# A change to a kernel

A Trainium2 kernel in raw Bass. Each change is traced through the code before it is run; then its result is given, and at the end why.

## The inputs

From the reference program:

~~~python
kernel_name = 'mk_adaln_attn_ffn_d1_seqx_r8_28af5c'
~~~

The reference program's inputs, by name, type and shape:

~~~text
x: float32 [16, 128, 128]
cond_1024: float32 [16, 128]
L0_cond_gate_w: float32 [384, 4]
L0_cond_gate_b: float32 [4]
L0_cond_time_w: float32 [128, 8]
L0_cond_time_b: float32 [8]
L0_cond_ew1: float32 [4, 128, 512]
L0_cond_eb1: float32 [4, 512]
L0_cond_ew2: float32 [4, 512, 128]
L0_cond_eb2: float32 [4, 128]
L0_cond_sw1: float32 [128, 512]
L0_cond_sb1: float32 [512]
L0_cond_sw2: float32 [512, 128]
L0_cond_sb2: float32 [128]
L0_attn_in_proj_w: float32 [772, 128]
L0_attn_conv_w: float32 [512, 4]
L0_attn_conv_b: float32 [512]
L0_attn_dt_bias: float32 [4]
L0_attn_A_log: float32 [4]
L0_attn_D: float32 [4]
L0_attn_norm_w: float32 [256]
L0_attn_out_proj_w: float32 [128, 256]
L0_cond2_weight_matrix: float32 [256, 128]
L0_cond2_W_proj: float32 [128, 128]
L0_cond2_b_proj: float32 [128]
L0_ffn_w1: float32 [512, 128]
L0_ffn_b1: float32 [512]
L0_ffn_w2: float32 [128, 512]
L0_ffn_b2: float32 [128]
~~~

## The kernel

This version passes the check below. Parts that the changes do not touch are left out, as marked.

~~~python
import concourse.bass as bass
from concourse import mybir
from contextlib import ExitStack
class Order:
    def __init__(self, eng, sem):
        self.eng, self.sem, self.count, self.turn, self.per = eng, sem, 0, None, 0
    def step(self, ins):
        self.count += 1
        ins.then_inc(self.sem, 1)
        return self.count
    def wait(self, mark=None):
        mark = self.count if mark is None else mark
        self.eng.wait_ge(self.sem, mark if self.turn is None else self.turn * self.per + mark)
    def link(self, ins):
        self.step(ins)
        self.wait()
# ... lines 17 to 20 left out
        self.turn, self.count = None, self.first + turns * self.per
class Stage:
# ... lines 23 to 27 left out
    def step(self, ins):
        self.n += 1
        ins.then_inc(self.sem, 1)
        return self.n
    def wait(self, mark=None):
        self.eng.wait_ge(self.sem, self.base + (self.n if mark is None else mark))
    def link(self, ins):
        self.step(ins)
        self.wait()
def build(nc, x, cond, gate_w, gate_b, time_w, time_b, ew1, eb1, ew2, eb2, sw1, sb1, sw2, sb2,
# ... lines 38 to 45 left out
    P = 128
    B, L, DM = x.shape
    E = gate_w.shape[1]
    H = sw1.shape[1]
    HC = H // P
    DI = out_w.shape[1]
    JI = DI // P
    NH = dt_bias.shape[0]
    HD = DI // NH
    CD = conv_w.shape[0]
    JC = CD // P
    KW = conv_w.shape[1]
    F = f_w1.shape[0]
    FC = F // P
    GB = 4
    NG = B // GB
    GT = GB * L
    L3 = L // 3
    EPS = 1e-5
    MAGIC = 1.5 * 2.0 ** 23
    K = 2
    U = GB * K
    XS, WS, CS, IS = 8.0, 1024.0, 8.0, 64.0
    ctx = ExitStack()
    with ctx:
        def sb(name, shape, dt=f32):
            return ctx.enter_context(nc.sbuf_tensor(name, shape, dt))
        def sem(name):
            return ctx.enter_context(nc.semaphore(name))
        bank = [ctx.enter_context(nc.psum_tensor(f"bank{i}", [P, 512], f32)) for i in range(8)]
# ... lines 76 to 91 left out
        C_SB1, C_CB, C_PB, C_NW, C_COND, C_END = 0, 4, 8, 9, 11, 27
# ... lines 93 to 96 left out
        in_nat = sb("in_nat", [P, 6, DM])
        in_nat_dt = sb("in_nat_dt", [NH, DM])
        TAP0 = DI + NH
        in_hi = sb("in_hi", [P, TAP0 + KW * CD], f16)
        in_lo = sb("in_lo", [P, TAP0 + KW * CD], f16)
        conv_w_sb = sb("conv_w_sb", [P, JC, KW])
# ... lines 103 to 105 left out
        D_all = sb("D_all", [P, NH])
        D_col = sb("D_col", [P, JI])
        out_nat = sb("out_nat", [P, DI])
        out_T = sb("out_T", [P, JI, DM])
        mix_sb = sb("mix_sb", [P, 2, P])
        proj_sb = sb("proj_sb", [P, P])
        w1_nat = sb("w1_nat", [P, FC, DM])
        w2_nat = sb("w2_nat", [P, F])
        w1_q = sb("w1_q", [P, FC, DM], bf16)
        w2_q = sb("w2_q", [P, F], bf16)
        w1_qT = sb("w1_qT", [P, F], bf16)
        w2_qT = sb("w2_qT", [P, FC, DM], bf16)
        b1_sb = sb("b1_sb", [P, F])
        b2_sb = sb("b2_sb", [P, DM])
        ident = sb("ident", [P, P])
        identb = sb("identb", [P, P], bf16)
        ident4 = sb("ident4", [P, NH, L])
        ones = sb("ones", [P, P])
# ... lines 124 to 152 left out
        hid_s = sb("hid_s", [P, HC, GT])
        pre = sb("pre", [P, 2, HC * L])
        hid = sb("hid", [P, 4, HC * L])
        dt_all = sb("dt_all", [P, B, NH])
        dA_all = sb("dA_all", [P, B, NH])
# ... lines 158 to 167 stand in the diff
        mixer = sb("mixer", [P, 2, NH * L])
        y_g = sb("y_g", [P, JI, GT])
        y_sq = sb("y_sq", [P, JI, GT])
        y_ms = sb("y_ms", [P, GB])
        y_r = sb("y_r", [P, GB])
        r_grp = sb("r_grp", [P, GB, DM])
# ... lines 174 to 182 stand in the diff
        wscale = sb("wscale", [P, 2])
        wtmp = ffn_work[:, 3, 1024:2048].rearrange("p (k n) -> p k n", k=2)
# ... lines 185 to 202 left out
        names = """bias_in down_s_in downs_in ident_ready
            shared_in experts_in rows_in gate_in in_in mix_in ffn_in out_sent
            v_order a_order p_order consts
            x_T_psum x_hi_ready x_lo_ready cols_psum cols_ready agg_psum agg_ready silu_ready gate_psum gl_ready
            prob_exp spread_ready sent_psum sent_ready gate_T_psum gate_T_ready slot_bias_psum slot_bias_ready
# ... lines 208 to 214 stand in the diff
            scan_done mix_ready y_psum y_g_ready y_sq_ready m_psum ss_psum ms_ready yr_ready
            r_grp_ready rT_psum rT_ready e_psum e_ready dA_grp_ready
# ... lines 217 to 219 left out
        x_in = [sem(f"x_in{g}") for g in range(NG)]
        ROWS = 5
# ... lines 222 to 228 stand in the diff
        @block.sync
        def _(sp):
# ... lines 231 to 233 left out
            sp.dma_start(up_nat[:, E, :], sw1).then_inc(s["shared_in"], 16)
            sp.dma_start(up_nat[:, 0:E, :], ew1.rearrange("e d h -> d e h")).then_inc(s["experts_in"], 16)
# ... lines 236 to 239 left out
            for dst, src in ((eb1_rows[:, :], eb1), (b2_rows[0:E, :], eb2),
                             (b2_rows[E:E + 1, :], sb2.rearrange("(c p) -> c p", p=P))):
                sp.dma_start(dst, src).then_inc(s["bias_in"], 16)
            for dst, src in ((in_nat[:, :, :], in_w[0:6 * P, :].rearrange("(c p) d -> p c d", p=P)),
                             (in_nat_dt[:, :], in_w[6 * P:6 * P + NH, :]),
                             (conv_w_sb[:, :, :], conv_w.rearrange("(c p) k -> p c k", p=P)),
                             (dt_bias_sb[:, :], dt_bias.partition_broadcast(P)),
                             (A_sb[:, :], A_log.partition_broadcast(P)),
# ... lines 248 to 255 stand in the diff
            sp.sem_inc(s["out_sent"], 16)
            with sp.Fori(0, NG) as g:
                sp.wait_ge(s["y_out_ready"], g + 2)
                sp.dma_start(out[bass.ds(g * GB, GB), :, :].rearrange("b t d -> t b d"),
                             y_out[:, :, :]).then_inc(s["out_sent"], 16)
            sp.wait_ge(s["out_sent"], 16 * (NG + 1))
        @block.gpsimd
        def _(pool):
# ... lines 264 to 267 left out
            pool.sem_inc(s["ident_ready"], 1)
            small = ((cond, C_COND), (sb1.rearrange("(c p) -> c p", p=P), C_SB1),
                     (conv_b.rearrange("(c p) -> c p", p=P), C_CB), (proj_b.rearrange("(c p) -> c p", p=P), C_PB),
                     (norm_w.rearrange("(c p) -> c p", p=P), C_NW))
# ... lines 272 to 277 stand in the diff
            order.step(pool.memset(ones[:, :], 1.0))
            order.step(pool.memset(minus_half[:, :], -0.5))
# ... lines 280 to 285 stand in the diff
            order.step(pool.affine_select(out=mask[:, 1:2], in_=mask[:, 1:2], compare_op=ALU.is_gt, fill=0.0,
                                          base=L3, pattern=[[0, 1]], channel_multiplier=-1))
# ... lines 288 to 291 left out
            order.wait()
            order.link(pool.tensor_tensor(mask[:, 1:2], mask[:, 1:2], part[:, :], ALU.add))
            pool.sem_inc(s["consts"], 1)
            order.step(pool.tensor_copy(identb[:, :], ident[:, :]))
            for h in range(NH):
# ... lines 297 to 307 stand in the diff
                    .then_inc(s["w_mask_T_ready"], 1)
            def residual(g):
# ... lines 310 to 323 stand in the diff
                pool.tensor_tensor(xD[:, :, :], xbc[:, 0:JI, :], D_col[:, :].unsqueeze(2).broadcast_to([P, JI, GT]),
# ... lines 325 to 354 left out
        def _(act):
            for dst, src in ((gate_w_sb[:, :, :], gate_w.rearrange("(j p) e -> p j e", p=P)),
# ... lines 357 to 359 left out
                act.dma_start(dst, src).then_inc(s["gate_in"], 16)
# ... lines 361 to 365 left out
            act.activation(cond_silu[:, :], col(C_COND, B), ACT.Silu).then_inc(s["silu_ready"], 1)
            act.wait_ge(s["shared_in"], 16)
            act.activation(up_hi[:, E * H:], up_nat[:, E, :], ACT.Copy, scale=WS).then_inc(s["up_hi_ready"], 1)
# ... lines 369 to 374 stand in the diff
                    .then_inc(s["up_hi_ready"], 1)
            act.sem_inc(s["gelu_done"], 2)
            act.sem_inc(s["y_s_copied"], 1)
            def shared_gelu(g, c):
                act.wait_ge(s["up_s_done"], g * HC + c + 1)
                act.activation(hid_s[:, c, :], bank[c % 3][:, :], ACT.Gelu_apprx_tanh, bias=col(C_SB1 + c),
                               scale=1.0 / (XS * WS)).then_inc(s["gelu_s_done"], 1)
# ... lines 382 to 385 left out
            def copy_shared(g, first):
# ... lines 387 to 390 left out
                act.copy(c_grp[:, :, :].rearrange("p b d -> p (b d)"), bank[3][:, :]).then_inc(s["y_s_copied"], 1)
            def first_parts(g):
# ... lines 393 to 398 stand in the diff
                if more:
                    act.wait_ge(s["down_s_done"], g + 1)
                    for c in range(HC):
# ... lines 402 to 407 stand in the diff
            for c in range(HC):
# ... lines 409 to 430 stand in the diff
            act.wait_ge(s["dt_w"], 1)
# ... lines 432 to 435 left out
            def silu_x(g, j):
                act.wait_ge(s["xbc_psum"], g * JC + j + 1)
# ... lines 438 to 442 left out
                act.activation(xbc[:, j, :], bank[j % 2][:, :], ACT.Silu, bias=col(C_CB + j),
                               scale=1.0 / (CS * IS)).then_inc(s["xbc_ready"], 1)
            def silu_z(g, j):
                act.wait_ge(s["z_psum"], g * JI + j + 1)
                act.wait_ge(s["y_g_ready"], (g + 1) * JI)
                act.activation(z_act[:, j, :], bank[j][:, :], ACT.Silu, scale=1.0 / (CS * IS)).then_inc(s["z_ready"], 1)
            def squares(g):
                for j in range(JI):
                    act.wait_ge(s["y_g_ready"], (g + 1) * JI + j + 1)
                    act.activation(y_sq[:, j, :], y_g[:, j, :], ACT.Square).then_inc(s["y_sq_ready"], 1)
# ... lines 453 to 458 stand in the diff
                    act.activation(sq_scr[:, b, 0:DM], e_all[:, bass.ds(g * GB + b, 1), :].rearrange("p b d -> p (b d)"),
                                   ACT.Square, accum_out=ssq[:, 0, b:b + 1]).then_inc(s["ssq1"], 1)
            def copy_q1_T(g):
                act.wait_ge(s["q1T_psum"], g + 1)
                act.copy(q1_T[:, :], bank[7][:, 0:GT // 2].bitcast(bf16)).then_inc(s["q1T_ready"], 1)
            def gelu(g, b):
                act.wait_ge(s["h_pre_ready"], g * GB + b + 1)
                act.activation(h_act[:, b, :], h_pre[:, b, :], ACT.Gelu).then_inc(s["h_act_ready"], 1)
            def squares_2(g, b):
                act.wait_ge(s["h_act_ready"], g * GB + b + 1)
                act.activation(sq_scr[:, b, :], h_act[:, b, :], ACT.Square,
                               accum_out=ssq[:, 1, b:b + 1]).then_inc(s["ssq2"], 1)
            def copy_q2_T(g, b):
                act.wait_ge(s["q2T_psum"], g * GB + b + 1)
                act.copy(q2_T[:, b, :], bank[5 + b % 2][:, 0:F // 2].bitcast(bf16)).then_inc(s["q2T_ready"], 1)
            def act_turn(i, proj=True, ssm=True, ffn=True):
# ... lines 475 to 500 left out
                if ssm:
                    copy_r_T(i)
# ... lines 503 to 508 stand in the diff
            with act.Fori(1, NG - 1) as i:
                act_turn(i)
            act_turn(NG - 1, proj=False)
            act_turn(NG, proj=False, ssm=False)
        @block.vector
# ... lines 514 to 519 stand in the diff
                v.scalar_tensor_tensor(out=x_lo[:, at], in0=bank[g][:, :], scalar=XS, in1=x_hi[:, at],
                                       op0=ALU.mult, op1=ALU.subtract).then_inc(s["x_lo_ready"], 1)
# ... lines 522 to 525 left out
            order.wait()
# ... lines 527 to 531 left out
            dve.sem_inc(s["agg_ready"], 1)
# ... lines 533 to 573 left out
            for k in range(K):
                ins = v.tensor_tensor(w_tok[:, :, :].rearrange("p (b k) e -> p b k e", k=K)[:, :, k, :],
# ... lines 576 to 578 left out
            order.wait()
            dve.sem_inc(s["sent_ready"], 1)
# ... lines 581 to 585 left out
            order.wait()
            dve.sem_inc(s["gate_T_ready"], 1)
            def up_second(e, n):
                dve.wait_ge(s["up_hi_ready"], n)
                v.scalar_tensor_tensor(out=up_lo[:, e * H:(e + 1) * H], in0=up_nat[:, e, :], scalar=WS,
# ... lines 591 to 601 stand in the diff
                dve.wait_ge(s["up_done"], g * U + u + 1)
                dve.wait_ge(s["gelu_done"], g * U + u + 1)
                bias = slot_bias[:, :, :, :].rearrange("p b k c -> p (b k) c")[:, bass.ds(g * U + u, 1), :]
                v.scalar_tensor_tensor(out=pre[:, u % 2, :].rearrange("p (c t) -> p c t", t=L),
# ... lines 606 to 608 left out
                                       op0=ALU.mult, op1=ALU.add).then_inc(s["pre_done"], 1)
            def add_slots(g):
# ... lines 611 to 613 left out
                for k in range(K):
                    for b in range(GB):
                        if k:
                            dve.wait_ge(s["v_order"], v0 + g * GB + b + 1)
                        w = w_slot[:, bass.ds(g * GB + b, 1), k]
                        ins = v.scalar_tensor_tensor(out=c_grp[:, b, :], in0=bank[4 + k][:, b * DM:(b + 1) * DM],
                                                     scalar=w, in1=c_grp[:, b, :], op0=ALU.mult, op1=ALU.add)
                        ins.then_inc(s["y_added"] if k else s["v_order"], 1)
            def second_parts(g):
                dve.wait_ge(s["c_hi_ready"], g + 1)
# ... lines 624 to 629 stand in the diff
                if more:
# ... lines 631 to 649 stand in the diff
                                        in1=dt_bias_sb[:, :].unsqueeze(1).broadcast_to([P, B, NH]),
                                        op0=ALU.mult, op1=ALU.add))
# ... lines 652 to 654 left out
            v.scalar_tensor_tensor(out=dt_t[0][:, :], in0=dts, scalar=2.0, in1=raw,
                                   op0=ALU.mult, op1=ALU.subtract).then_inc(s["dt_in"], 1)
            dve.wait_ge(s["dt_exp"], 2)
            v.tensor_scalar(dt_t[2][:, :], dt_t[1][:, :], 1.0, None, ALU.add).then_inc(s["dt_w"], 1)
# ... lines 659 to 662 left out
            link(v.tensor_tensor(dt_t[3][:, :], dt_t[3][:, :], dt_t[1][:, :], ALU.subtract))
# ... lines 664 to 714 stand in the diff
                    dtb = dt_all[:, bass.ds(g * GB + 2 * m, 2), :].rearrange("p b h -> p (b h)")
                    v.tensor_tensor(x_dt[:, 2 * m:2 * m + 2, :].rearrange("p b (h q) -> p (b h) q", q=HD),
                                    bank[2 + m][:, :].rearrange("p (m q) -> p m q", q=HD),
# ... lines 718 to 724 stand in the diff
                                     data1=ident4[:, :, :].rearrange("p h t -> p (h t)"), initial=0.0,
                                     op0=ALU.mult, op1=ALU.add).then_inc(s["scan_done"], 1)
# ... lines 727 to 736 left out
            def gate_y(g):
# ... lines 738 to 743 left out
                for j in range(JI):
                    own_b.wait(j + 1)
# ... lines 746 to 751 left out
            def add_residual(g):
                dve.wait_ge(s["yr_ready"], g + 1)
                dve.wait_ge(s["res_b2_ready"], g + 1)
                for b in range(GB):
                    v.scalar_tensor_tensor(out=r_grp[:, b, :], in0=bank[4][:, b * DM:(b + 1) * DM],
# ... lines 757 to 765 stand in the diff
                own_c.step(v.tensor_reduce(amax[:, 0, :], e_all[:, bass.ds(g * GB, GB), :], AX.X, ALU.max,
# ... lines 767 to 809 left out
            def output(g):
# ... lines 811 to 813 left out
                for b in range(GB):
                    ins = v.scalar_tensor_tensor(out=y_out[:, b, :], in0=bank[7][:, b * DM:(b + 1) * DM],
# ... lines 816 to 819 left out
            def vector_turn(i, ssm=True, ffn=True):
                if ffn:
# ... lines 822 to 828 stand in the diff
                if ffn:
# ... lines 830 to 849 left out
                if ssm:
                    add_residual(i)
# ... lines 852 to 859 stand in the diff
            with dve.Fori(1, NG) as i:
# ... lines 861 to 863 left out
        def _(pe):
            mm, tr = pe.matmul, pe.transpose
# ... lines 866 to 872 left out
            tr(bank[6][:, 0:C_END], rows[:, :], ident[0:C_END, 0:C_END]).then_inc(s["cols_psum"], 1)
            pe.wait_ge(s["silu_ready"], 1)
            pe.wait_ge(s["gate_in"], 64)
            mm(bank[7][0:B, 16:16 + 2 * E], cond_silu[:, :], time_w_sb[:, :], start=True, stop=True)
            pe.wait_ge(s["agg_ready"], 1)
# ... lines 878 to 883 stand in the diff
                return mm(dst, w_lo, m_hi, start=False, stop=True)
            def shared_up(g, c, first=False):
# ... lines 886 to 890 left out
                at = bass.ds(g * GT, GT)
                three(bank[c % 3][:, :], up_hi[:, w], up_lo[:, w], x_hi[:, at], x_lo[:, at])\
                    .then_inc(s["up_s_done"], 1)
            def shared_down(g):
# ... lines 895 to 897 left out
                for b in range(GB):
                    dst = bank[3][:, b * DM:(b + 1) * DM]
# ... lines 900 to 904 left out
            def slot_up(g, u, e_at):
# ... lines 906 to 909 left out
                at = bass.ds(g * GT + u // K * L, L)
# ... lines 911 to 942 left out
            tr(bank[6][0:E + 1, 128:256], mask[:, :], ident[:, :]).then_inc(s["gate_T_psum"], 1)
            pe.wait_ge(s["gate_T_ready"], 1)
            pe.wait_ge(s["bias_in"], 48)
            for c in range(HC):
# ... lines 947 to 952 stand in the diff
            for c in range(HC):
                shared_up(0, c, True)
            pe.wait_ge(s["sent_ready"], 1)
            pe.wait_ge(s["up_lo_ready"], E + 1)
# ... lines 957 to 965 stand in the diff
                    slot_up(g, u, e_at[u])
# ... lines 967 to 973 left out
                if more:
                    shared_up(g + 1, 2)
                    shared_up(g + 1, 3)
# ... lines 977 to 1005 stand in the diff
                at = slice(b * L, (b + 1) * L)
# ... lines 1007 to 1033 stand in the diff
                else:
                    pe.wait_ge(s["xbc_ready"], g * JC + j - 1)
                dst = bank[j % 2][:, :].rearrange("p (b t) -> p b t", t=L)
# ... lines 1037 to 1043 stand in the diff
                    ins = mm(dst[:, :, to], in_lo[:, w], hi[:, :, of], start=False, stop=(k == KW - 1))
                ins.then_inc(s["xbc_psum"], 1)
            def z_proj(g, j):
                pe.wait_ge(s["xbc_ready"], g * JC + 2 + j + 1)
                w, at = slice(j * P, (j + 1) * P), bass.ds(g * GT, GT)
                three(bank[j][:, :], in_hi[:, w], in_lo[:, w], c_hi[:, at], c_lo[:, at]).then_inc(s["z_psum"], 1)
            def transpose_x(g):
                pe.wait_ge(s["xbc_ready"], g * JC + JI)
                pe.wait_ge(s["e_ready"], g + 1)
# ... lines 1053 to 1058 left out
            def c_dot_b(g):
                pe.wait_ge(s["xbc_ready"], (g + 1) * JC)
                for b in range(GB):
                    ins = mm(bank[4][:, b * L:(b + 1) * L], xbc[:, JI, b * L:(b + 1) * L],
# ... lines 1063 to 1076 stand in the diff
                pe.wait_ge(s["mix_ready"], g * GB + b + 1)
                pe.wait_ge(s["x_dt_ready"], g * 2 + 2)
                for h in range(NH):
                    lo = h % 2 * HD
# ... lines 1081 to 1083 left out
            def out_proj(g):
                pe.wait_ge(s["y_g_ready"], (g + 2) * JI)
# ... lines 1086 to 1089 left out
            def sum_squares(g):
                pe.wait_ge(s["y_sq_ready"], (g + 1) * JI)
# ... lines 1092 to 1096 left out
            def transpose_r(g):
                pe.wait_ge(s["r_grp_ready"], (g + 1) * GB)
                for b in range(GB):
                    ins = tr(bank[2][:, b * L:(b + 1) * L], r_grp[:, b, :], ident[:, :])
                ins.then_inc(s["rT_psum"], 1)
# ... lines 1102 to 1109 stand in the diff
                pe.wait_ge(s["y_out_ready"], g + 1)
                for b in range(GB):
# ... lines 1112 to 1135 left out
            def tensor_turn(i, proj=True, ssm=True, ffn=True):
# ... lines 1137 to 1182 left out
                    mix_product(i)
                if ffn:
# ... lines 1185 to 1192 stand in the diff
            tensor_turn(NG - 1, proj=False)
            tensor_turn(NG, proj=False, ssm=False)
# ... lines 1195 to 1215 left out
~~~

## The check

Each version is built for the chip and then run in the instruction-level simulator with its race detector on. The run must end, and the outputs must be finite and agree with the reference within bounds. A version can fail by a data race, a semaphore race, a deadlock, NaN or inf, wrong values, a read of memory that it has not written, or a refusal by the build. The simulator fills memory that was never written with NaN and refuses most reads of bytes that still belong to an earlier tile.

## Change 1, to the kernel above

~~~diff
--- before.py
+++ after.py
@@ -158,10 +158,10 @@
         dt_t = [sb(f"dt_t{i}", [P, B * NH]) for i in range(4)]
         dA_rest = sb("dA_rest", [P, 2, B * NH])
         dA_parts = sb("dA_parts", [P, 3, B * NH], bf16)
-        dA_grp = sb("dA_grp", [P, 3, GB * NH], bf16)
         ffn_work = sb("ffn_work", [P, 4, 2048])
         z_act = sb("z_act", [P, JI, GT])
         xD = sb("xD", [P, JI, GT])
+        in_tap = xD[:, 0, :].rearrange("p (c d) -> p c d", d=DM)
         xbc = sb("xbc", [P, JC, GT])
         x_dt = sb("x_dt", [P, GB, DI])
         decay = sb("decay", [P, 2, NH * L])
@@ -174,9 +174,9 @@
         r_T = sb("r_T", [P, GT])
         u_T = sb("u_T", [P, B])
         uw = sb("uw", [B, P])
-        e_bias = hid_s[:, :, :].rearrange("p c (b d) -> p (c b) d", d=P)
+        uw_rest = sb("uw_rest", [B, 2, P])
+        uw_parts = sb("uw_parts", [P, 3, P], bf16)
         e_all = up_nat[:, 0:E, :].rearrange("p e (b d) -> p (e b) d", d=DM)
-        in_taps = ffn_work[:, 0, :].rearrange("p (k n) -> p k n", k=KW)
         wabs = ffn_work[:, 3, 0:1024].rearrange("p (k n) -> p k n", k=2)
         wsum = sb("wsum", [P, 2])
         wmean = sb("wmean", [P, 2])
@@ -208,7 +208,7 @@
             w_slot_ready w_mask_T_ready up_hi_ready up_lo_ready
             up_s_done up_done pre_done gelu_s_done gelu_done down_s_done down_done y_s_copied y_added
             c_T_psum c_hi_ready c_lo_ready res_ready dt_psum
-            in_psum in_hi_ready in_ready out_psum out_ready D_col_ready in_taps_ready u_psum u_ready uw_psum uw_ready eb_psum eb_ready
+            in_psum in_hi_ready in_ready out_psum out_ready in_tap_ready u_psum u_ready uw_psum uw_ready eb_psum eb_ready
             abs_done sum_psum wmean_ready w_q_ready w_qT_psum w_qT_ready
             dt_in dt_exp dt_w dt_ln dt_mul
             z_psum z_ready xbc_psum xbc_ready xD_ready res_b2_ready v_b v_c dA_ready xs_T_psum x_dt_ready g_psum bc_psum
@@ -222,7 +222,7 @@
         def col(c, n=1):
             return cols[:, c:c + n]
         def in_part(k):
-            return slice(TAP0 + (k - 1) * CD, TAP0 + k * CD) if k else slice(0, TAP0)
+            return slice(0, TAP0) if k is None else bass.ds(TAP0 + k * CD, CD)
         def grp(t, g):
             return t[:, bass.ds(g * GB, GB), :].rearrange("p b d -> p (b d)")
         block = ctx.enter_context(nc.Block())
@@ -248,8 +248,6 @@
                              (D_all[:, :], D.partition_broadcast(P)),
                              (out_nat[:, :], out_w)):
                 sp.dma_start(dst, src).then_inc(s["in_in"], 16)
-            for dst, src in ((mix_sb[:, :, :], mix_w.rearrange("(k p) c -> p k c", p=P)), (proj_sb[:, :], proj_w)):
-                sp.dma_start(dst, src).then_inc(s["mix_in"], 16)
             for dst, src in ((w1_nat[:, :, :], f_w1.rearrange("(c p) d -> p c d", p=P)), (w2_nat[:, :], f_w2),
                              (b1_sb[:, :], f_b1.partition_broadcast(P)), (b2_sb[:, :], f_b2.partition_broadcast(P))):
                 sp.dma_start(dst, src).then_inc(s["ffn_in"], 16)
@@ -272,6 +270,8 @@
             for src, c in small:
                 pool.dma_start(rows[c:c + src.shape[0], :], src).then_inc(s["rows_in"], 16)
             assert len(small) == ROWS
+            for dst, src in ((mix_sb[:, :, :], mix_w.rearrange("(k p) c -> p k c", p=P)), (proj_sb[:, :], proj_w)):
+                pool.dma_start(dst, src).then_inc(s["mix_in"], 16)
             order.step(pool.memset(mask[:, :], 1.0))
             order.step(pool.memset(part[:, :], 1.0))
             order.step(pool.memset(lower[:, :, :], 1.0))
@@ -280,6 +280,7 @@
             for e in range(E):
                 order.step(pool.memset(number[:, :, e:e + 1], float(e)))
             order.step(pool.memset(w_all[:, :], 1.0))
+            order.step(pool.memset(uw_parts[:, :, :], 0.0))
             order.wait()
             order.step(pool.affine_select(out=part[:, :], in_=part[:, :], compare_op=ALU.is_ge, fill=0.0,
                                           base=-2 * L3, pattern=[[0, 1]], channel_multiplier=1))
@@ -297,11 +298,6 @@
                 order.step(pool.tensor_copy(ident4[:, h, :], ident[:, :]))
             order.wait()
             pool.sem_inc(s["consts"], 1)
-            pool.wait_ge(s["in_in"], 16 * 7)
-            for k in range(KW):
-                pool.tensor_tensor(in_taps[:, k, :].rearrange("p (c d) -> p c d", d=DM), in_nat[:, JI:, :],
-                                   conv_w_sb[:, :, KW - 1 - k:KW - k].broadcast_to([P, JC, DM]), ALU.mult)\
-                    .then_inc(s["in_taps_ready"], 1)
             def bias_weights(g):
                 pool.tensor_tensor(w_mask_T[:, :, :], w_T[:, bass.ds(g * GB, GB)].unsqueeze(2).broadcast_to([E + 1, GB, L]),
                                    mask_T[:, :].unsqueeze(1).broadcast_to([E + 1, GB, L]), ALU.mult)\
@@ -310,14 +306,29 @@
                 pool.wait_ge(s["y_added"], (g + 2) * GB)
                 pool.tensor_tensor(grp(res, g), c_grp[:, :, :].rearrange("p b d -> p (b d)"), grp(x_tok, g), ALU.add)\
                     .then_inc(s["res_ready"], 1)
+            def times_tap(k):
+                pool.tensor_tensor(in_tap[:, :, :], in_nat[:, JI:, :],
+                                   conv_w_sb[:, :, bass.ds(k, 1)].broadcast_to([P, JC, DM]), ALU.mult)\
+                    .then_inc(s["in_tap_ready"], 1)
             pool.wait_ge(s["gate_T_ready"], 1)
             bias_weights(0)
+            pool.wait_ge(s["in_in"], 16 * 7)
+            times_tap(0)
+            pool.wait_ge(s["wmean_ready"], 1)
+            for k, (nat, q) in enumerate(((w1_nat[:, :, :].rearrange("p c d -> p (c d)"),
+                                           w1_q[:, :, :].rearrange("p c d -> p (c d)")),
+                                          (w2_nat[:, :], w2_q[:, :]))):
+                order.link(pool.tensor_scalar(wtmp[:, k, :], nat, wscale[:, k:k + 1], MAGIC, ALU.mult, ALU.add))
+                order.link(pool.tensor_scalar(wtmp[:, k, :], wtmp[:, k, :], MAGIC, 1.0, ALU.subtract, ALU.min))
+                pool.tensor_scalar(q, wtmp[:, k, :], -1.0, None, ALU.max).then_inc(s["w_q_ready"], 1)
             with pool.Fori(0, NG - 1) as g:
                 pool.wait_ge(s["down_s_done"], g + 1)
                 bias_weights(g + 1)
                 residual(g)
+                pool.wait_ge(s["in_psum"], g + 2)
+                times_tap(g + 1)
             residual(NG - 1)
-            pool.wait_ge(s["D_col_ready"], 1)
+            pool.wait_ge(s["out_ready"], 1)
             def times_D(g):
                 pool.wait_ge(s["xbc_ready"], g * JC + JI)
                 pool.wait_ge(s["y_g_ready"], (g + 1) * JI)
@@ -369,6 +380,8 @@
             act.wait_ge(s["gl_ready"], 1)
             act.activation(prob[:, :], gl[:, :], ACT.Exp, bias=gmax[:, 0:1], accum_out=gsum[:, 0:1])\
                 .then_inc(s["prob_exp"], 1)
+            act.wait_ge(s["u_psum"], 1)
+            act.activation(u_T[:, :], bank[3][:, 0:B], ACT.Gelu, bias=col(C_PB)).then_inc(s["u_ready"], 1)
             act.wait_ge(s["experts_in"], 16)
             for e in range(E):
                 act.activation(up_hi[:, e * H:(e + 1) * H], up_nat[:, e, :], ACT.Copy, scale=WS)\
@@ -393,6 +406,11 @@
                 act.wait_ge(s["c_T_psum"], g + 1)
                 act.activation(c_hi[:, bass.ds(g * GT, GT)], bank[6][:, :], ACT.Copy, scale=CS)\
                     .then_inc(s["c_hi_ready"], 1)
+            def in_first(k, n):
+                act.wait_ge(s["in_psum"], n)
+                at = in_part(k)
+                act.activation(in_hi[:, at], bank[7][:, 0:TAP0 if k is None else CD], ACT.Copy, scale=IS)\
+                    .then_inc(s["in_hi_ready"], 1)
             def act_group(g, more):
                 for u in range(2, U):
                     slot_gelu(g, u)
@@ -402,6 +420,7 @@
                         shared_gelu(g + 1, c)
                     slot_gelu(g + 1, 0)
                     slot_gelu(g + 1, 1)
+                in_first(g, g + 2)
                 first_parts(g)
                 if more:
                     copy_shared(g + 1, False)
@@ -409,22 +428,18 @@
                 shared_gelu(0, c)
             slot_gelu(0, 0)
             slot_gelu(0, 1)
+            in_first(None, 1)
+            act.wait_ge(s["ffn_in"], 64)
+            act.activation(wabs[:, 0, :], w1_nat[:, :, :].rearrange("p c d -> p (c d)"), ACT.Abs,
+                           accum_out=wsum[:, 0:1]).then_inc(s["abs_done"], 1)
+            act.activation(wabs[:, 1, :], w2_nat[:, :], ACT.Abs, accum_out=wsum[:, 1:2]).then_inc(s["abs_done"], 1)
             copy_shared(0, True)
             with act.Fori(0, NG - 1) as g:
                 act_group(g, True)
             act_group(NG - 1, False)
-            act.wait_ge(s["in_in"], 16 * 7)
-            for k in range(KW + 1):
-                act.wait_ge(s["in_psum"], k + 1)
-                at = in_part(k)
-                act.activation(in_hi[:, at], bank[k % 2][:, 0:at.stop - at.start], ACT.Copy, scale=IS)\
-                    .then_inc(s["in_hi_ready"], 1)
-            act.wait_ge(s["u_psum"], 1)
-            act.activation(u_T[:, :], bank[3][:, 0:B], ACT.Gelu, bias=col(C_PB)).then_inc(s["u_ready"], 1)
-            act.wait_ge(s["ffn_in"], 64)
-            act.activation(wabs[:, 0, :], w1_nat[:, :, :].rearrange("p c d -> p (c d)"), ACT.Abs,
-                           accum_out=wsum[:, 0:1]).then_inc(s["abs_done"], 1)
-            act.activation(wabs[:, 1, :], w2_nat[:, :], ACT.Abs, accum_out=wsum[:, 1:2]).then_inc(s["abs_done"], 1)
+            for k, dst in enumerate((w1_qT[:, :], w2_qT[:, :, :].rearrange("p c d -> p (c d)"))):
+                act.wait_ge(s["w_qT_psum"], k + 1)
+                act.copy(dst, bank[6 - k][:, 0:256].bitcast(bf16)).then_inc(s["w_qT_ready"], 1)
             act.activation(A_pos[:, :], A_sb[:, :], ACT.Exp).then_inc(s["dt_exp"], 1)
             act.wait_ge(s["dt_in"], 1)
             act.activation(dt_t[1][:, :], dt_t[0][:, :], ACT.Exp, scale=-1.0).then_inc(s["dt_exp"], 1)
@@ -453,6 +468,9 @@
             def copy_r_T(g):
                 act.wait_ge(s["rT_psum"], g + 1)
                 act.copy(r_T[:, :], bank[2][:, :]).then_inc(s["rT_ready"], 1)
+            def copy_e(g):
+                act.wait_ge(s["e_psum"], g + 1)
+                act.copy(grp(e_all, g), bank[3][:, :]).then_inc(s["e_ready"], 1)
             def squares_1(g):
                 act.wait_ge(s["e_ready"], g + 2)
                 for b in range(GB):
@@ -503,6 +521,9 @@
                 if ffn:
                     copy_q2_T(i - 1, 2)
                     copy_q2_T(i - 1, 3)
+                if ssm:
+                    copy_e(i)
+            act.sem_inc(s["e_ready"], 1)
             act.sem_inc(s["z_ready"], JI)
             act_turn(-1, ssm=False, ffn=False)
             act_turn(0, ffn=False)
@@ -514,6 +535,12 @@
         def _(dve):
             order = Order(dve, s["v_order"])
             v, link = nc.vector, order.link
+            def exact_parts(whole, rest, parts, n):
+                for k in range(3):
+                    link(v.tensor_copy(parts[0:n, k, :], whole))
+                    if k < 2:
+                        link(v.tensor_tensor(rest[0:n, k, :], whole, parts[0:n, k, :], ALU.subtract))
+                        whole = rest[0:n, k, :]
             for g in range(NG):
                 dve.wait_ge(s["x_hi_ready"], g + 1)
                 at = slice(g * GT, (g + 1) * GT)
@@ -591,11 +618,16 @@
                                        in1=up_hi[:, e * H:(e + 1) * H], op0=ALU.mult, op1=ALU.subtract)\
                     .then_inc(s["up_lo_ready"], 1)
             up_second(E, 1)
+            dve.wait_ge(s["uw_psum"], 1)
+            link(v.tensor_copy(uw[:, :], bank[3][0:B, 0:P]))
+            dve.sem_inc(s["uw_ready"], 1)
+            exact_parts(uw[:, :], uw_rest, uw_parts, B)
             for e in range(E):
                 up_second(e, e + 2)
             dve.wait_ge(s["slot_bias_psum"], 1)
             link(v.tensor_copy(slot_bias[:, :, :, :].rearrange("p b k c -> p c k b"),
                                bank[7][:, 0:HC * K * B].rearrange("p (c k b) -> p c k b", k=K, b=B)))
+            dve.sem_inc(s["slot_bias_ready"], 1)
             dve.sem_inc(s["c_lo_ready"], 1)
             dve.sem_inc(s["y_added"], GB)
             def slot_pre(g, u):
@@ -624,6 +656,11 @@
                 v.scalar_tensor_tensor(out=c_lo[:, bass.ds(g * GT, GT)], in0=bank[6][:, :], scalar=CS,
                                        in1=c_hi[:, bass.ds(g * GT, GT)], op0=ALU.mult, op1=ALU.subtract)\
                     .then_inc(s["c_lo_ready"], 1)
+            def in_second(k, n):
+                dve.wait_ge(s["in_hi_ready"], n)
+                at = in_part(k)
+                v.scalar_tensor_tensor(out=in_lo[:, at], in0=bank[7][:, 0:TAP0 if k is None else CD], scalar=IS,
+                                       in1=in_hi[:, at], op0=ALU.mult, op1=ALU.subtract).then_inc(s["in_ready"], 1)
             def vector_group(g, more):
                 for u in range(2, U):
                     slot_pre(g, u)
@@ -631,19 +668,28 @@
                     slot_pre(g + 1, 0)
                     slot_pre(g + 1, 1)
                 add_slots(g)
+                in_second(g, g + 2)
                 second_parts(g)
-            v0 = order.count
             slot_pre(0, 0)
             slot_pre(0, 1)
+            in_second(None, 1)
+            dve.wait_ge(s["out_psum"], 1)
+            for j in range(JI):
+                order.step(v.tensor_scalar(out_T[:, j, :], bank[6][:, j * P:(j + 1) * P], col(C_NW + j), None, ALU.mult))
+            for h in range(NH):
+                lo = h % 2 * HD
+                order.step(v.tensor_copy(D_col[lo:lo + HD, h // 2:h // 2 + 1], D_all[lo:lo + HD, h:h + 1]))
+            order.wait()
+            dve.sem_inc(s["out_ready"], 1)
+            dve.wait_ge(s["sum_psum"], 1)
+            link(v.tensor_scalar(wmean[:, :], bank[7][:, 0:2], 1.0 / (F * DM), 1e-5, ALU.mult, ALU.max))
+            link(v.reciprocal(wscale[:, :], wmean[:, :]))
+            dve.sem_inc(s["wmean_ready"], 1)
+            v0 = order.count
             with dve.Fori(0, NG - 1) as g:
                 vector_group(g, True)
             vector_group(NG - 1, False)
             order.count += NG * GB
-            for k in range(KW + 1):
-                dve.wait_ge(s["in_hi_ready"], k + 1)
-                at = in_part(k)
-                v.scalar_tensor_tensor(out=in_lo[:, at], in0=bank[k % 2][:, 0:at.stop - at.start], scalar=IS,
-                                       in1=in_hi[:, at], op0=ALU.mult, op1=ALU.subtract).then_inc(s["in_ready"], 1)
             dve.wait_ge(s["dt_psum"], 1)
             link(v.scalar_tensor_tensor(out=dt_raw[:, :, :], in0=bank[7][:, 0:B * NH].rearrange("p (b h) -> p b h", h=NH),
                                         scalar=1.0 / (CS * IS),
@@ -664,51 +710,14 @@
             link(v.tensor_tensor(dts, dts, dt_t[3][:, :], ALU.add))
             v.tensor_tensor(dt_t[0][:, :].rearrange("p (b h) -> p b h", h=NH), dt_all[:, :, :],
                             A_pos[:, :].unsqueeze(1).broadcast_to([P, B, NH]), ALU.mult).then_inc(s["dt_mul"], 1)
-            dve.wait_ge(s["out_psum"], 1)
-            for j in range(JI):
-                v.tensor_scalar(out_T[:, j, :], bank[2][:, j * P:(j + 1) * P], col(C_NW + j), None, ALU.mult)\
-                    .then_inc(s["out_ready"], 1)
-            for h in range(NH):
-                lo = h % 2 * HD
-                order.step(v.tensor_copy(D_col[lo:lo + HD, h // 2:h // 2 + 1], D_all[lo:lo + HD, h:h + 1]))
-            order.wait()
-            dve.sem_inc(s["D_col_ready"], 1)
-            dve.wait_ge(s["uw_psum"], 1)
-            v.tensor_copy(uw[:, :], bank[4][0:B, 0:P]).then_inc(s["uw_ready"], 1)
-            for g in range(NG):
-                dve.wait_ge(s["eb_psum"], g + 1)
-                v.tensor_copy(e_bias[:, g * GB:(g + 1) * GB, :].rearrange("p b c -> p (b c)"), bank[g][:, :])\
-                    .then_inc(s["eb_ready"], 1)
-            dve.wait_ge(s["sum_psum"], 1)
-            link(v.tensor_scalar(wmean[:, :], bank[5][:, 0:2], 1.0 / (F * DM), 1e-5, ALU.mult, ALU.max))
-            link(v.reciprocal(wscale[:, :], wmean[:, :]))
-            for k, (nat, q) in enumerate(((w1_nat[:, :, :].rearrange("p c d -> p (c d)"),
-                                           w1_q[:, :, :].rearrange("p c d -> p (c d)")),
-                                          (w2_nat[:, :], w2_q[:, :]))):
-                link(v.tensor_scalar(wtmp[:, k, :], nat, wscale[:, k:k + 1], MAGIC, ALU.mult, ALU.add))
-                link(v.tensor_scalar(wtmp[:, k, :], wtmp[:, k, :], MAGIC, 1.0, ALU.subtract, ALU.min))
-                v.tensor_scalar(q, wtmp[:, k, :], -1.0, None, ALU.max).then_inc(s["w_q_ready"], 1)
-            for k, dst in enumerate((w1_qT[:, :], w2_qT[:, :, :].rearrange("p c d -> p (c d)"))):
-                dve.wait_ge(s["w_qT_psum"], k + 1)
-                v.tensor_copy(dst, bank[6 - k][:, 0:256].bitcast(bf16)).then_inc(s["w_qT_ready"], 1)
             dve.wait_ge(s["dt_exp"], 3)
             link(v.memset(dA_all[0:1, :, :], 0.0))
-            rest = dA_all[:, :, :].rearrange("p b h -> p (b h)")
-            for k in range(3):
-                link(v.tensor_copy(dA_parts[:, k, :], rest))
-                if k < 2:
-                    link(v.tensor_tensor(dA_rest[:, k, :], rest, dA_parts[:, k, :], ALU.subtract))
-                    rest = dA_rest[:, k, :]
-            dve.wait_ge(s["eb_ready"], NG)
+            exact_parts(dA_all[:, :, :].rearrange("p b h -> p (b h)"), dA_rest, dA_parts, P)
+            dve.sem_inc(s["dA_ready"], 1)
             own_b = Stage(dve, s["v_b"], JI)
             own_c = Stage(dve, s["v_c"], 1 + 5 + GB + GB + 5 + GB)
-            dve.sem_inc(s["e_ready"], 1)
             dve.sem_inc(s["y_g_ready"], JI)
             dve.sem_inc(s["y_out_ready"], 1)
-            def group_decays(g):
-                dve.wait_ge(s["bc_psum"], g * GB + GB)
-                v.tensor_copy(dA_grp[:, :, :], dA_parts[:, :, bass.ds(g * GB * NH, GB * NH)])\
-                    .then_inc(s["dA_grp_ready"], 1)
             def x_times_dt(g):
                 for m in range(2):
                     dve.wait_ge(s["xs_T_psum"], g * 2 + 2 + m + 1)
@@ -718,7 +727,7 @@
                                     dtb.unsqueeze(2).broadcast_to([P, 2 * NH, HD]),
                                     ALU.mult).then_inc(s["x_dt_ready"], 1)
             def scan(g, b):
-                dve.wait_ge(s["bc_psum"], g * GB + GB + b + 1)
+                dve.wait_ge(s["bc_psum"], g * GB + b + 1)
                 if b >= 2:
                     dve.wait_ge(s["mix_ready"], g * GB + b - 1)
                 v.tensor_tensor_scan(out=decay[:, b % 2, :], data0=bank[5 + b % 2][:, :],
@@ -757,9 +766,6 @@
                                            scalar=y_r[:, b:b + 1],
                                            in1=res[:, bass.ds(g * GB + b, 1), :].rearrange("p b d -> p (b d)"),
                                            op0=ALU.mult, op1=ALU.add).then_inc(s["r_grp_ready"], 1)
-            def mixed(g):
-                dve.wait_ge(s["e_psum"], g + 1)
-                v.tensor_tensor(grp(e_all, g), bank[3][:, :], grp(e_bias, g), ALU.add).then_inc(s["e_ready"], 1)
             def largest_1(g):
                 own_c.group(g)
                 dve.wait_ge(s["e_ready"], g + 2)
@@ -822,7 +828,6 @@
                     largest_1(i - 1)
                     mean_squares(i - 1, 0)
                 if ssm:
-                    group_decays(i)
                     x_times_dt(i)
                     scan(i, 0)
                     mix(i, 0)
@@ -852,8 +857,6 @@
                 if ffn:
                     scales(i - 1, 1)
                     round_2(i - 1)
-                if ssm:
-                    mixed(i)
                 if ffn:
                     output(i - 1)
             vector_turn(0, ffn=False)
@@ -878,6 +881,8 @@
             for j in range(3):
                 ins = mm(bank[7][0:B, 32:32 + E], agg[:, j, :], gate_w_sb[:, j, :], start=(j == 0), stop=(j == 2))
             ins.then_inc(s["gate_psum"], 1)
+            pe.wait_ge(s["mix_in"], 32)
+            mm(bank[3][:, 0:B], proj_sb[:, :], col(C_COND, B), start=True, stop=True).then_inc(s["u_psum"], 1)
             def three(dst, w_hi, w_lo, m_hi, m_lo):
                 mm(dst, w_hi, m_hi, start=True, stop=False)
                 mm(dst, w_hi, m_lo, start=False, stop=False)
@@ -947,6 +952,8 @@
                 ins = mm(bank[7][:, c * K * B:(c + 1) * K * B], eb1_rows[:, c * P:(c + 1) * P],
                          pick_T[:, :, :].rearrange("e k b -> e (k b)"), start=True, stop=True)
             ins.then_inc(s["slot_bias_psum"], 1)
+            pe.wait_ge(s["u_ready"], 1)
+            mm(bank[3][0:B, 0:P], u_T[:, :], mix_sb[:, 0, :], start=True, stop=True).then_inc(s["uw_psum"], 1)
             pe.sem_inc(s["down_done"], 4)
             pe.wait_ge(s["x_lo_ready"], NG)
             pe.wait_ge(s["up_lo_ready"], 1)
@@ -957,9 +964,29 @@
             e_at = slot_experts(0, K)
             slot_up(0, 0, e_at[0])
             slot_up(0, 1, e_at[1])
+            pe.wait_ge(s["in_in"], 16 * 7)
+            pe.wait_ge(s["slot_bias_ready"], 1)
+            for j in range(JI):
+                tr(bank[7][:, j * P:(j + 1) * P], in_nat[:, j, :], ident[:, :])
+            tr(bank[7][:, DI:DI + NH], in_nat_dt[:, :], ident[0:NH, 0:NH]).then_inc(s["in_psum"], 1)
+            for j in range(JI):
+                ins = tr(bank[6][:, j * P:(j + 1) * P], out_nat[:, j * P:(j + 1) * P], ident[:, :])
+            ins.then_inc(s["out_psum"], 1)
+            pe.wait_ge(s["uw_ready"], 1)
             pe.wait_ge(s["down_s_in"], 16)
             shared_down(0)
+            pe.wait_ge(s["in_ready"], 1)
+            pe.wait_ge(s["abs_done"], 2)
+            mm(bank[7][:, 0:2], ones[:, :], wsum[:, :], start=True, stop=True).then_inc(s["sum_psum"], 1)
+            pe.wait_ge(s["out_ready"], 1)
+            pe.wait_ge(s["wmean_ready"], 1)
             pe.wait_ge(s["downs_in"], 16)
+            def transpose_tap(g):
+                pe.wait_ge(s["in_tap_ready"], g + 1)
+                pe.wait_ge(s["in_ready"], g + 1)
+                for c in range(JC):
+                    ins = tr(bank[7][:, c * P:(c + 1) * P], in_tap[:, c, :], ident[:, :])
+                ins.then_inc(s["in_psum"], 1)
             def tensor_group(g, more):
                 e_at = slot_experts(g * U, U)
                 for u in range(2, U):
@@ -977,29 +1004,13 @@
                     e_next = slot_experts((g + 1) * U, K)
                     slot_up(g + 1, 0, e_next[0])
                     slot_up(g + 1, 1, e_next[1])
+                transpose_tap(g)
                 transpose_c(g)
                 if more:
                     shared_down(g + 1)
             with pe.Fori(0, NG - 1) as g:
                 tensor_group(g, True)
             tensor_group(NG - 1, False)
-            pe.wait_ge(s["in_in"], 16 * 7)
-            for j in range(JI):
-                tr(bank[0][:, j * P:(j + 1) * P], in_nat[:, j, :], ident[:, :])
-            tr(bank[0][:, DI:DI + NH], in_nat_dt[:, :], ident[0:NH, 0:NH]).then_inc(s["in_psum"], 1)
-            pe.wait_ge(s["in_taps_ready"], KW)
-            for k in range(1, KW + 1):
-                if k >= 2:
-                    pe.wait_ge(s["in_ready"], k - 1)
-                for c in range(JC):
-                    ins = tr(bank[k % 2][:, c * P:(c + 1) * P], in_taps[:, k - 1, c * P:(c + 1) * P], ident[:, :])
-                ins.then_inc(s["in_psum"], 1)
-            for j in range(JI):
-                ins = tr(bank[2][:, j * P:(j + 1) * P], out_nat[:, j * P:(j + 1) * P], ident[:, :])
-            ins.then_inc(s["out_psum"], 1)
-            pe.wait_ge(s["mix_in"], 32)
-            mm(bank[3][:, 0:B], proj_sb[:, :], col(C_COND, B), start=True, stop=True).then_inc(s["u_psum"], 1)
-            pe.wait_ge(s["u_ready"], 1)
             pe.wait_ge(s["in_ready"], KW + 1)
             pe.wait_ge(s["c_lo_ready"], NG + 1)
             for b in range(B):
@@ -1007,27 +1018,12 @@
                 w = slice(DI, DI + NH)
                 ins = three(bank[7][:, b * NH:(b + 1) * NH], c_hi[:, at], c_lo[:, at], in_hi[:, w], in_lo[:, w])
             ins.then_inc(s["dt_psum"], 1)
-            mm(bank[4][0:B, 0:P], u_T[:, :], mix_sb[:, 0, :], start=True, stop=True).then_inc(s["uw_psum"], 1)
-            pe.wait_ge(s["abs_done"], 2)
-            mm(bank[5][:, 0:2], ones[:, :], wsum[:, :], start=True, stop=True).then_inc(s["sum_psum"], 1)
-            pe.wait_ge(s["uw_ready"], 1)
-            for g in range(NG):
-                if g == 2:
-                    pe.wait_ge(s["out_ready"], JI)
-                for b in range(GB):
-                    bb = g * GB + b
-                    ins = mm(bank[g][:, b * P:(b + 1) * P], ident[0:B, bb:bb + 1].broadcast_to([B, P]), uw[:, :],
-                             start=True, stop=True)
-                ins.then_inc(s["eb_psum"], 1)
             for k, (q, bk) in enumerate(((w1_q, 6), (w2_q, 5))):
                 pe.wait_ge(s["w_q_ready"], k + 1)
                 for c in range(FC):
                     src = q[:, c, :] if k == 0 else q[:, c * P:(c + 1) * P]
                     ins = tr(bank[bk][:, c * P // 2:(c + 1) * P // 2].bitcast(bf16), src, identb[:, :])
                 ins.then_inc(s["w_qT_psum"], 1)
-            pe.wait_ge(s["w_qT_ready"], 2)
-            pe.wait_ge(s["eb_ready"], NG)
-            pe.wait_ge(s["dt_in"], 1)
             def conv_proj(g, j):
                 if j < 2:
                     pe.wait_ge(s["z_ready"], g * JI + j + 1)
@@ -1037,7 +1033,8 @@
                 hi = c_hi[:, bass.ds(g * GT, GT)].rearrange("p (b t) -> p b t", t=L)
                 lo = c_lo[:, bass.ds(g * GT, GT)].rearrange("p (b t) -> p b t", t=L)
                 for k in range(KW):
-                    w = slice(TAP0 + k * CD + j * P, TAP0 + k * CD + (j + 1) * P)
+                    w0 = TAP0 + (KW - 1 - k) * CD + j * P
+                    w = slice(w0, w0 + P)
                     to, of = slice(k, L), slice(0, L - k)
                     mm(dst[:, :, to], in_hi[:, w], hi[:, :, of], start=(k == 0), stop=False)
                     mm(dst[:, :, to], in_hi[:, w], lo[:, :, of], start=False, stop=False)
@@ -1063,14 +1060,12 @@
                              xbc[:, JI + 1, b * L:(b + 1) * L], start=True, stop=True)
                 ins.then_inc(s["g_psum"], 1)
             def spread_decays(g, b):
-                if b == 0:
-                    pe.wait_ge(s["dA_grp_ready"], g + 1)
                 if b >= 2:
                     pe.wait_ge(s["scan_done"], g * GB + b - 1)
                 for h in range(NH):
                     for k in range(3):
                         ins = mm(bank[5 + b % 2][:, h * L:(h + 1) * L],
-                                 dA_grp[:, k, b * NH + h:b * NH + h + 1].broadcast_to([P, P]), identb[:, :],
+                                 dA_parts[:, k, bass.ds((g * GB + b) * NH + h, 1)].broadcast_to([P, P]), identb[:, :],
                                  start=(k == 0), stop=(k == 2))
                 ins.then_inc(s["bc_psum"], 1)
             def heads(g, b):
@@ -1102,8 +1097,11 @@
             def mix_product(g):
                 pe.wait_ge(s["rT_ready"], g + 1)
                 for b in range(GB):
-                    ins = mm(bank[3][:, b * P:(b + 1) * P], r_T[:, b * L:(b + 1) * L], mix_sb[:, 1, :],
-                             start=True, stop=True)
+                    dst = bank[3][:, b * P:(b + 1) * P]
+                    for k in range(3):
+                        mm(dst, identb[:, bass.ds(g * GB + b, 1)].broadcast_to([P, P]), uw_parts[:, k, :],
+                           start=(k == 0), stop=False)
+                    ins = mm(dst, r_T[:, b * L:(b + 1) * L], mix_sb[:, 1, :], start=False, stop=True)
                 ins.then_inc(s["e_psum"], 1)
             def transpose_q1(g):
                 pe.wait_ge(s["q1_ready"], g + 1)
@@ -1185,8 +1183,9 @@
                     ffn_down(i - 1)
             pe.sem_inc(s["xs_T_psum"], 2)
             pe.sem_inc(s["g_psum"], 1)
-            pe.sem_inc(s["bc_psum"], GB)
             tensor_turn(-1, ssm=False, ffn=False)
+            pe.wait_ge(s["dA_ready"], 1)
+            pe.wait_ge(s["w_qT_ready"], 2)
             tensor_turn(0, ffn=False)
             with pe.Fori(1, NG - 1) as i:
                 tensor_turn(i)
~~~

### Trace

1. Inventory, in diff order.
- Buffers: `dA_grp` goes. `in_tap` aliases `xD[:, 0, :]`. `e_bias` (on `hid_s`) and `in_taps` (on `ffn_work` row 0) go. `uw_rest` and `uw_parts` are new.
- Names: `in_tap_ready` replaces `D_col_ready in_taps_ready`. `in_part(None)` covers 0:TAP0; `in_part(k)` is a dynamic slice.
- DMA: the `mix_in` loads move from SP to the Pool queue.
- Pool: memset of `uw_parts`, `times_tap`, weight quantising, wait on `out_ready` 1.
- ACT: `u_T` early, `in_first` per group, abs early, `w_qT` copies, `copy_e`, and the `e_ready` pre-increment.
- DVE: `exact_parts`, uw copy, `slot_bias_ready`, `in_second`, `out_T`, `D_col`, `wmean` early, `v0` later. `group_decays`, `mixed` and the eb copies go.
- PE: u and uw in bank 3, in-transposes and the sum in bank 7, out-transposes in bank 6, `transpose_tap`, tap order in `conv_proj`, decays straight from `dA_parts`, uw folded into `mix_product`, new waits before turn 0.

2. Shapes. `C_COND, C_END = 11, 27` gives B=16, so NG=4. `in_nat` has 6 chunks and `in_nat[:, JI:, :]` must match JC; with JI=2, JC=4, CD=512, GT=512. `in_tap` is 4x128=512, one row of `xD`. Four groups must supply KW taps, since PE waits for `in_ready` KW+1. The final value is 1+NG=5, which fits KW=4. The old `in_taps` (2048 = KW x 512) fixes KW's value at 4.

3. Do taps and weights still pair? Formerly block k held `conv_w[KW-1-k]` and was read at k. Now block g holds `conv_w[g]`, and the read is at `(KW - 1 - k) * CD`. Same product.

4. The single `in_tap` buffer. `times_tap(0)` raises `in_tap_ready` to 1. `transpose_tap(0)` waits for 1 and raises `in_psum` to 2. In the Pool loop with g=0, `pool.wait_ge(s["in_psum"], g + 2)` waits for 2, then writes tap 1. At g=2 it waits for 4 and writes tap 3; `transpose_tap(3)` needs 4. The later `times_D` write to `xD` needs `xbc_ready`, which follows PE's `in_ready` 5, so every tap transpose is finished.

5. Bank 7. The slot-bias read ends before `slot_bias_ready`, which PE awaits before the in-transposes. ACT reads at `in_psum` 1, DVE at `in_hi_ready` 1, and PE writes the sum after `in_ready` 1. DVE's read precedes `wmean_ready`, awaited before the loop. Then `transpose_tap(g)` waits for `in_ready` g+1: at g=0 that is 1, at g=3 it is 4. ACT and DVE never read together, since DVE waits for ACT's completion. The bank of `slot_up` is in omitted lines and cannot be tested.

6. Bank 6. Out-transposes are read by DVE at `out_psum`. PE waits for `out_ready` 1 before any `transpose_c`. `D_all` and `out_nat` are covered because PE awaited all seven `in_in` loads (112). ACT lost its own `in_in` wait before `A_sb`, but its `in_psum` wait carries the same fact.

7. Bank 3. Is it still holding transposed x of group 3 when u is written? DVE's loop reads `bank[g]` after `x_hi_ready` g+1, so ACT's read is covered. PE has waited for `agg_ready`, raised after an `order.wait()` on DVE ops queued behind the x_lo reads. The Trainium skill describes the VectorE queue as strict FIFO, with the next op held until the pipe empties, so a later op's completion follows those reads. Next, u is read before `u_ready`, awaited by the uw product; uw is copied before `uw_ready`, awaited before `shared_down(0)`. This is the thinnest ordering so far, but it holds.

8. Could the prologue cycle? PE needs `uw_ready`; DVE gives it after `up_second(E, 1)` and `uw_psum`, which PE issued already. PE needs `slot_bias_ready`, which needs ACT's expert conversions; ACT gets there after `u_psum`, early on PE. `abs_done` comes before ACT's `copy_shared(0, True)`, so ACT is not waiting for PE's group work. DVE then gives `out_ready` and `wmean_ready`. Pool's quantising needs only `wmean_ready`; `bias_weights(1)` comes after it. The chain advances.

9. Inside group g: PE runs `transpose_tap(g)` before `transpose_c(g)`; ACT `in_first(g)` before `first_parts(g)`; DVE `in_second(g)` after `add_slots(g)`. All follow the same order. Last group: `in_psum` 5, `in_hi_ready` 5, `in_ready` 5.

10. `v0`. New `order.step` calls now lie before `v0 = order.count`. In the loop only the k=0 products raise `v_order`, four per group, so `v0 + g * GB + b + 1` is exact, and `order.count += NG * GB` restores the count. The closure reads `v0` only when `add_slots` is called, after assignment.

11. Weight quantising on Pool. The first two steps for each weight are linked; `wtmp` is disjoint from `wabs`. PE awaits `w_q_ready`, which also covers `identb`. ACT copies banks 6 and 5, and PE awaits `w_qT_ready` 2 before turn 0 uses those banks. Earlier readers: bank 6 by `c_lo_ready` NG+1, bank 5 by DVE order before it. Hidden aliases of `ffn_work` in the expert phase cannot be checked.

12. Removed waits on PE. `dt_in` protected bank 7's dt values; turn -1 is projection only, and `dA_ready`, awaited before turn 0, follows that read. `eb_ready` guarded reads that no longer exist.

13. Decays. The pre-increment of GB is gone, and `scan` now waits for `g * GB + b + 1`: g=0,b=0 is 1; g=3,b=3 is 16. Does removing the `dA_grp_ready` wait expose bank 5 or 6? For g≥1, PE's `heads(g-1, 3)` waited for `mix_ready` of b=3, hence after scans 2 and 3 on DVE. ACT's q2T reads in those banks precede `q2T_ready`; PE's wait on it is not printed, though `ffn_down` must consume that data. `dA_parts` is constant after `dA_ready`, so it has no overwrite hazard.

14. `mix_product`. Rows 0:16 of `uw_parts` come from `exact_parts`, and rows 16:128 from Pool's memset. That memset is awaited before `consts`, and PE's transpose of `mask` leads to DVE's gate work before the overwrite. The identity column selects row g*GB+b. Three bf16 parts rebuild fp32 closely. Each b opens with start=True and closes before the next opens, so bits cleared in the bank harm no open sum.

15. `e_ready`. ACT now makes the pre-increment and all copies. `transpose_x(g)` waits for g+1, so group g-1's bank 3 read is done; `largest_1` waits for g+2. ACT takes `copy_e` after `copy_r_T`, which feeds `mix_product`, so no cycle. `e_all` lies over `up_nat`, whose DVE readers finished before the group loop.

16. Space grows by 1024+768-96=1696 bytes per partition; the total cannot be formed. Operands are legal: Pool touches only SBUF, and dynamic bf16 columns start on a 2-byte boundary.

17. No fault is found. The riskiest new access is the u product in bank 3, closed by `pe.wait_ge(s["agg_ready"], 1)` with DVE's in-order queue; next is bank 5 without the group wait, closed by `mix_ready`. Remaining doubt lies in omitted bank choices and aliases. The forecast is a pass.

Verdict before the run: it passes the check (chance of passing: 79 in 100).

### Result

The version passed the check.

## Why change 1 passed

A near version failed with a data race:

~~~text
PsumBankConflict: PSUM bank conflict (core 0): PE WRITE(bank7) and the earlier DVE READ(bank7) both use PSUM bank 7, partitions 0-31, and nothing orders them: the earlier instruction is DVE instruction #61 and engine PE is only synchronized with DVE instructions through #60.
Prior Instruction I-780 : DVE TensorCopy wait:S[slot_bias_psum]>=1 out=[dt.float32@slot_bias_set:[[128, 128], [1, 4], [4, 2], [8, 16]]] in=[dt.float32@bank7_set:[[512, 128], [1, 128]]]  update:S[v_order]++1
[cut]
~~~

From that version to this one:

~~~diff
--- before.py
+++ after.py
@@ -628,4 +628,5 @@
             link(v.tensor_copy(slot_bias[:, :, :, :].rearrange("p b k c -> p c k b"),
                                bank[7][:, 0:HC * K * B].rearrange("p (c k b) -> p c k b", k=K, b=B)))
+            dve.sem_inc(s["slot_bias_ready"], 1)
             dve.sem_inc(s["c_lo_ready"], 1)
             dve.sem_inc(s["y_added"], GB)
@@ -965,4 +966,5 @@
             slot_up(0, 1, e_at[1])
             pe.wait_ge(s["in_in"], 16 * 7)
+            pe.wait_ge(s["slot_bias_ready"], 1)
             for j in range(JI):
                 tr(bank[7][:, j * P:(j + 1) * P], in_nat[:, j, :], ident[:, :])
~~~

The place most easily broken is PSUM bank 7 in the prologue. The change moves the input transposes up, so PE writes `tr(bank[7][:, j * P:(j + 1) * P], in_nat[:, j, :], ident[:, :])` soon after the slot-bias products, which DVE still has to copy out of the same bank. PE's own `slot_bias_psum` increment says only that the products are written, not that they were read.

The line that keeps it right is `pe.wait_ge(s["slot_bias_ready"], 1)`, fed by `dve.sem_inc(s["slot_bias_ready"], 1)`. That increment stands behind `link(v.tensor_copy(slot_bias...))`, and `link` waits for the copy's completion on `v_order`, so the increment cannot run ahead of the read.

The near version lacks exactly these two lines. Its message names the pair: a PE write of bank 7 against the earlier DVE TensorCopy that waits for `slot_bias_psum`, DVE instruction #61, with PE synchronized only through #60. The deciding rule is in the message and in the skill's PSUM page: two engines on one bank and quadrant need an order, whatever the columns. In the kernel before the change there was no `in_first`: ACT's loop over the input parts read `bank[k % 2]`, the input transposes went to banks 0 and 1, and the next printed bank 7 write, the dt product, came after `pe.wait_ge(s["c_lo_ready"], NG + 1)`, whose first increment follows the same copy.

On a chip. No chip run of this version is shown, and a pass in the simulator leaves that open.

The trace in hindsight. The forecast was right. Step 5 decided it: "The slot-bias read ends before `slot_bias_ready`, which PE awaits before the in-transposes" is the pair in the near version's message. Step 16's "1024+768-96=1696" can be recounted. `uw_rest` is 2 x 128 x 4 = 1024 bytes, `uw_parts` 3 x 128 x 2 = 768, and the removed `dA_grp` 3 x GB x NH x 2 = 24 x NH; 96 needs NH=4, which is right, so the sum is 1696 and the step stands. 

Steps 5 and 11 left the `slot_up` bank and aliases of `ffn_work` to omitted lines, and step 13 inferred the q2T wait; the pass settles these for the simulator only.

To carry over. When a product or transpose is moved earlier into a PSUM bank, list the last reader of that bank on every other engine and find the wait on that reader's completion; the semaphore that announced the data is not enough.
